# A change to a kernel

A Trainium2 kernel in raw Bass. Each change is traced through the code before it is run; then its result is given, and at the end why.

## The inputs

From the reference program:

~~~python
kernel_name = 'mk_adaln_attn_ffn_d2_seqx_r8_344e35'
~~~

The reference program's inputs, by name, type and shape:

~~~text
x: float32 [8, 128, 128]
cond_1024: float32 [8, 128]
L0_cond_router_W: float32 [256, 8]
L0_cond_router_bias: float32 [8]
L0_cond_w1: float32 [128, 256]
L0_cond_w3: float32 [128, 256]
L0_cond_w2: float32 [256, 128]
L0_cond_W1e: float32 [8, 128, 128]
L0_cond_W2e: float32 [8, 128, 128]
L0_attn_Win_f: float32 [512, 128]
L0_attn_convw_f: float32 [256, 4]
L0_attn_convb_f: float32 [256]
L0_attn_Wx_f: float32 [72, 256]
L0_attn_Wdt_f: float32 [256, 8]
L0_attn_bdt_f: float32 [256]
L0_attn_Alog_f: float32 [256, 32]
L0_attn_Dp_f: float32 [256]
L0_attn_Wout_f: float32 [128, 256]
L0_attn_ln_g_f: float32 [128]
L0_attn_ln_b_f: float32 [128]
L0_attn_Win_b: float32 [512, 128]
L0_attn_convw_b: float32 [256, 4]
L0_attn_convb_b: float32 [256]
L0_attn_Wx_b: float32 [72, 256]
L0_attn_Wdt_b: float32 [256, 8]
L0_attn_bdt_b: float32 [256]
L0_attn_Alog_b: float32 [256, 32]
L0_attn_Dp_b: float32 [256]
L0_attn_Wout_b: float32 [128, 256]
L0_attn_ln_g_b: float32 [128]
L0_attn_ln_b_b: float32 [128]
L0_attn_Wfuse: float32 [128, 256]
L0_attn_bfuse: float32 [128]
L0_cond2_Wx: float32 [128, 128]
L0_cond2_Wh: float32 [128, 128]
L0_cond2_b: float32 [128]
L0_ffn_weight: float32 [128, 128]
L1_cond_Wx: float32 [128, 512]
L1_cond_Wh: float32 [128, 512]
L1_cond_b: float32 [512]
L1_attn_Wr: float32 [128, 128]
L1_attn_Wk: float32 [128, 128]
L1_attn_Wv: float32 [128, 128]
L1_attn_Wo: float32 [128, 128]
L1_attn_decay: float32 [128]
L1_attn_ln_w: float32 [128]
L1_cond2_W1: float32 [128, 128]
L1_cond2_b1: float32 [128]
L1_cond2_W2: float32 [128, 128]
L1_cond2_b2: float32 [128]
L1_ffn_Wr: float32 [128, 8]
L1_ffn_router_bias: float32 [8]
L1_ffn_Wg: float32 [4, 128, 64]
L1_ffn_Wu: float32 [4, 128, 64]
L1_ffn_Wd: float32 [4, 64, 128]
L1_ffn_conv_w: float32 [4, 1, 128]
L1_ffn_conv_b: float32 [128]
~~~

## The kernel

This version passes the check below. Parts that the changes do not touch are left out, as marked.

~~~python
from contextlib import ExitStack
import concourse.bass as bass
from concourse import mybir
F32 = mybir.dt.float32
BF16 = mybir.dt.bfloat16
F16 = mybir.dt.float16
U32 = mybir.dt.uint32
ALU = mybir.AluOpType
ACT = mybir.ActivationFunctionType
AX_X = mybir.AxisListType.X
B, T, D = 8, 128, 128
N = B * T
HALF = N // 2
HB = B // 2
DI, NS, DC, DR = 256, 32, 4, 8
HS, E = 256, 8
G4 = 4
CH = 8
NCH = T // CH
CHB = CH * B
PT = 16
PW, PIECES = PT * B, T // PT
# ... lines 23 to 28 left out
def columns(parts):
    at, place = 0, {}
    for name, width in parts:
# ... lines 32 to 34 left out
MAMBA = [("WinuT", DI), ("WinzT", DI), ("taps", DC * DI), ("WxBD", 2 * BD), ("WxC", 2 * 3 * NS), ("WdtP", DI),
         ("WoutT", 2 * D), ("Alog", 2 * NS), ("convb", 2), ("bdt", 2), ("Dp", 2), ("ln_g", 1), ("ln_b", 1)]
PACK0, W0 = columns([("xT", N), ("condT", B), ("RWx", E), ("RWt", E), ("rbias", E), ("decay", 1),
                     ("w1", HS), ("w3", HS), ("w2", HS), ("W1e", E * 128), ("W2e", E * 128)])
PACK1, W1 = columns([(f"{n}_{d}", w) for d in "fb" for n, w in MAMBA]
                    + [("WfT", 2 * D), ("bfuse", 1), ("WxR", D), ("WhR", D), ("bR", 1), ("WqT", D),
                       ("WxL", 4 * D), ("WhL", 4 * D), ("bL", D), ("WrT", D), ("WkT", D), ("WvT", D),
                       ("WoT", D), ("ln_w", 1), ("C1T", D), ("C2T", D), ("cb1", 1), ("cb2", 1),
                       ("fWr", E), ("frb", E), ("Wg", 256), ("Wu", 256), ("Wd", 256), ("fcw", DC), ("fcb", 1)])
CONF, WF = columns([("iota8", E), ("ident", 128), ("mean", 128), ("iotat", T), ("gate_lift", 1)])
CONB, WB = columns([("identb", 128), ("pick8", E * 128), ("less_mid", 3 * NS), ("less_lo", 3 * NS), ("pick46", 128),
                    ("gate_rows", G4 * CHB), ("pickpair", 256), ("pick32", NS * 128)])
def build(nc, pack0, pack1, conf, conb, rows, out):
    ctx = ExitStack()
    with ctx:
        scopes = [ctx]
        def sb(name, shape, dt=F32):
            return scopes[-1].enter_context(nc.sbuf_tensor(name, shape, dt))
        def sem(name):
            return ctx.enter_context(nc.semaphore(name))
# ... lines 55 to 58 left out
        PS = ctx.enter_context(nc.psum_tensor("PS", [128, 8, 512], F32))
        def w(name):
            for src, place in ((p0, PACK0), (p1, PACK1), (cf, CONF), (cb, CONB)):
                if name in place:
                    a, b = place[name]
                    return src[:, a:b]
            raise KeyError(name)
        xT = w("xT")
        condT = w("condT")
        ident = w("ident")
        meanw = w("mean")
        pick32 = w("pick32")
        PADT = DC - 1 + T
        uin = [sb("uin_f", [128, B, PADT]), sb("uin_r", [128, B, PADT])]
        lnout = [sb("ln_fwd", [128, HALF]), sb("ln_bwd", [128, HALF])]
# ... lines 74 to 80 stand in the diff
        bLs = sb("bLs", [96, D])
        brest = sb("brest", [96, D])
        bmid = sb("bmid", [96, D], BF16)
        bL3 = sb("bL3", [96, D], BF16)
        Wh3 = sb("Wh3", [128, 3, 4 * D], BF16)
        Wx3 = p0[:, PACK0["w1"][0]:PACK0["w2"][1]].bitcast(BF16).rearrange("p (i n) -> p i n", i=3)
        wrest = sb("wrest", [128, 4 * D])
# ... lines 88 to 90 left out
        keep = sb("keep", [128, PW])
# ... lines 92 to 94 left out
        WoC = sb("WoC", [128, 2, 2, D])
        WfG = sb("WfG", [128, 2, D])
        bF = sb("bF", [128, 1])
        class Router:
            def __init__(self, name):
# ... lines 100 to 112 left out
                self.parts = sb(name + "_parts", [128, 8, 3 * E], BF16)
                self.gT = sb(name + "_gT", [3 * E, N], BF16)
                self.logits = sem(name + "_logits")
                self.scored = sem(name + "_scored")
                self.step = sem(name + "_step")
                self.turned = sem(name + "_turned")
                self.gates = sem(name + "_gates")
# ... lines 120 to 123 left out
            def dve(self, eng, bias, bank, multiply, consts):
                done = [0]
                def after(ins):
                    done[0] += 1
                    ins.then_inc(self.step, 1)
                    eng.wait_ge(self.step, done[0])
                eng.wait_ge(self.scored, 1)
                after(eng.tensor_tensor(self.sel[:, :, :], self.s[:, :, :],
                                        bias.unsqueeze(1).to_broadcast([128, 8, E]), ALU.add))
# ... lines 133 to 140 left out
                after(eng.tensor_copy(self.idf[:, :, :], self.idx[:, :, 0:2]))
                eng.wait_ge(consts, 16)
                iota = w("iota8").unsqueeze(1).unsqueeze(1).to_broadcast([128, 8, 2, E])
                after(eng.tensor_tensor(self.hot[:, :, :, :], iota,
                                        self.idf[:, :, :].unsqueeze(3).to_broadcast([128, 8, 2, E]), ALU.is_equal))
                after(eng.tensor_tensor(self.mask[:, :, :], self.hot[:, :, 0, :], self.hot[:, :, 1, :], ALU.add))
                after(eng.tensor_tensor(self.ss[:, :, :], self.s[:, :, :], self.mask[:, :, :], ALU.mult))
                after(eng.tensor_reduce(self.den[:, :], self.ss[:, :, :], AX_X, ALU.add))
                after(eng.tensor_scalar(self.rec[:, :], self.den[:, :], 1e-9, None, ALU.add))
                after(eng.reciprocal(self.rec[:, :], self.rec[:, :]))
                after(eng.tensor_scalar(self.flag[:, :], self.den[:, :], 1e-9, None, ALU.is_gt))
                after(eng.tensor_tensor(self.rec[:, :], self.rec[:, :], self.flag[:, :], ALU.mult))
                after(eng.tensor_scalar(self.flag[:, :], self.flag[:, :], -0.5, 0.5, ALU.mult, ALU.add))
                after(eng.tensor_tensor(self.comb[:, :, :], self.ss[:, :, :],
                                        self.rec[:, :].unsqueeze(2).to_broadcast([128, 8, E]), ALU.mult))
                after(eng.tensor_tensor(self.mask[:, :, :], self.mask[:, :, :],
                                        self.flag[:, :].unsqueeze(2).to_broadcast([128, 8, E]), ALU.mult))
                after(eng.tensor_tensor(self.comb[:, :, :], self.comb[:, :, :], self.mask[:, :, :], ALU.add))
                multiply(0)
                after(eng.tensor_copy(self.parts[:, :, 0:E], self.comb[:, :, :]))
                after(eng.tensor_tensor(self.rest[:, :, :], self.comb[:, :, :], self.parts[:, :, 0:E], ALU.subtract))
                after(eng.tensor_copy(self.parts[:, :, E:2 * E], self.rest[:, :, :]))
                after(eng.tensor_tensor(self.parts[:, :, 2 * E:3 * E], self.rest[:, :, :],
                                        self.parts[:, :, E:2 * E], ALU.subtract))
# ... lines 165 to 168 left out
            def pe_turn(self, eng, bank):
# ... lines 170 to 172 left out
                for t in range(8):
                    mm = eng.transpose(turned[:, t * 128:(t + 1) * 128], self.parts[:, t, :], w("identb"))
                mm.then_inc(self.turned, 1)
        loads = ("tokens", "routing", "shared", "experts", "consts", "weights", "picks")
        loaded = {name: sem("loaded_" + name) for name in loads}
        prep_act = sem("prep_act")
        prep_dve = sem("prep_dve")
        prep_pe = sem("prep_pe")
        prep_pool = sem("prep_pool")
        f_mwo = sem("prep_wout_sums")
        pads = sem("pads")
        absw = sb("absw", [128, D])
# ... lines 185 to 191 stand in the diff
        gate = sb("gate", [128, B])
        c2t = sb("c2t", [128, B])
        c2v = sb("c2v", [128, B])
        cb12 = sb("cb12", [128, 2])
        prep_c2h = sem("prep_c2h")
        ones = sb("ones_", [128, 128])
        cw = sb("cond_weights", [128, B, E])
        f_cond = sem("cond_weighted")
# ... lines 200 to 218 left out
        rows_out = sem("rows_out")
        f_u, f_th, f_v, f_uc, f_zp, f_tz, f_z, f_bc, f_dtr, f_part, f_sub, f_dtp, f_spv, f_abs, f_e, f_ln, f_q, \
            f_dt, f_dtu, f_far = (sem("front_" + n) for n in (
                "u", "th", "v", "uc", "zp", "tz", "z", "bc", "dtr", "part", "sub", "dtp", "spv", "abs", "e", "ln", "q",
                "dt", "dtu", "far"))
        f_rest, f_max = sem("front_rest"), sem("front_max")
        k_yz, k_o, k_sq, k_cen, k_var, k_rstd, k_n, k_fuse, k_x1 = (
            sem("back_" + n) for n in ("yz", "o", "sq", "cen", "var", "rstd", "n", "fuse", "x1"))
# ... lines 227 to 231 left out
        def pos(eng, s, v):
            if v > 0:
                eng.wait_ge(s, v)
# ... lines 235 to 238 left out
        def side_pe(eng, m, cb, cf):
            X = turn_bank(cf, m)
            if cf is not None:
                th, d = divmod(cf, 2)
                tag = "fb"[d]
                if m < 2 * DC + 1 and m != DC:
# ... lines 245 to 259 left out
                    mm = eng.matmul(X, w("taps_" + tag)[:, k * DI + h * 128:k * DI + (h + 1) * 128],
                                    uin[d][:, th * HB:(th + 1) * HB, k:k + T], start=(k == 0), stop=(k == DC - 1))
                    if k == DC - 1:
                        mm.then_inc(f_u, 1)
# ... lines 264 to 273 left out
                elif m in (10, 11, 19, 20):
# ... lines 275 to 280 left out
                    mm = eng.matmul(X[0:width, :], w(name + tag)[:, h * width:(h + 1) * width], uc[:, cf % 2, h, :],
                                    start=(h == 0), stop=(h == 1), skip_group_check=True)
                    if h:
                        mm.then_inc(f_bc, 1)
                elif m in (21, 22):
                    i = m - 21
                    eng.wait_ge(f_part, 3 * cf + i + 1)
                    eng.matmul(X[0:96, :], w(("less_mid", "less_lo")[i])[0:96, :], bc3[:, cf % 2, :],
                               start=False, stop=True, skip_group_check=True).then_inc(f_sub, 1)
# ... lines 290 to 297 left out
            if cb is not None:
                if m in (23, 24):
# ... lines 300 to 309 left out
                    mm = eng.matmul(X, WoC[:, cb % 2, h, :], yz[:, h, :], start=(h == 0), stop=(h == 1))
                    if h:
                        mm.then_inc(k_o, 1)
                elif m == 25:
                    eng.wait_ge(k_sq, cb + 1)
                    eng.wait_ge(k_cen, cb + 1)
                    eng.matmul(X, meanw, sq[:, :], start=True, stop=True).then_inc(k_var, 1)
                elif m in (29, 30) and cb % 2 == 1:
# ... lines 318 to 321 left out
                    mm = eng.matmul(X, WfG[:, i, :], lnout[i][:, :], start=(i == 0), stop=(i == 1))
                    if i:
                        mm.then_inc(k_fuse, 1)
        def side_act(eng, m, cb, cf):
            X = turn_bank(cf, m)
            if cf is not None:
# ... lines 328 to 330 left out
                elif m in (3, 8):
# ... lines 332 to 334 left out
                    eng.activation(th_[:, h, :], X, ACT.Tanh, scale=0.5, bias=cbh[:, d, h:h + 1]).then_inc(f_th, 1)
                    eng.wait_ge(f_th, 2 * cf + h + 1)
                    eng.activation(th_[:, h, :], th_[:, h, :], ACT.Identity, bias=eps[:, 2:3]).then_inc(f_v, 1)
                elif m in (15, 17):
# ... lines 339 to 341 left out
                    eng.activation(th_[:, h, :], X, ACT.Tanh, scale=0.5).then_inc(f_tz, 1)
# ... lines 343 to 356 left out
                elif m in (13, 14):
# ... lines 358 to 360 left out
                    eng.activation(spv[:, h, :], X, ACT.Identity, bias=col("bdt", d, h)).then_inc(f_spv, 1)
# ... lines 362 to 371 left out
            if cf is not None and m == 19:
                for h in range(2):
                    eng.wait_ge(f_e, 2 * cf + h + 1)
                    pos(eng, f_dt, cf)
                    eng.activation(spq[:, h, :], spe[:, h, :], ACT.Identity, bias=eps[:, 2:3]).then_inc(f_q, 1)
# ... lines 377 to 380 left out
            if cf is not None and m in (20, 21):
                h = m - 20
                eng.wait_ge(f_e, 2 * cf + 2)
                eng.activation(spl[:, h, :], spe[:, h, :], ACT.Ln, bias=eps[:, 2:3]).then_inc(f_ln, 1)
            if cb is not None:
# ... lines 386 to 390 left out
                elif m == 25:
                    eng.wait_ge(k_var, cb + 1)
                    eng.activation(sd[:, :], X, ACT.Ln, bias=eps[:, 0:1]).then_inc(k_rstd, 1)
# ... lines 394 to 463 left out
        m_a, m_b, m_act, m_mul, m_acc, m_in, m_rev = (sem("moe_" + n)
# ... lines 465 to 476 left out
        def load_inputs(eng):
# ... lines 478 to 485 left out
            load(p1, pack1, PACK1, "WinuT_f", "fcb", "weights")
# ... lines 487 to 489 left out
        def moe_pool(eng):
# ... lines 491 to 500 left out
            def did(ins):
                nonlocal n
                n += 1
                ins.then_inc(prep_pool, 1)
            def after(ins):
                did(ins)
                eng.wait_ge(prep_pool, n)
            eng.wait_ge(loaded["weights"], 16)
            eng.wait_ge(loaded["consts"], 16)
            for d, tag in enumerate("fb"):
                taps = w("taps_" + tag).rearrange("p (k i) -> p k i", i=DI)
                did(eng.tensor_tensor(taps, taps, w("WinuT_" + tag).unsqueeze(1).to_broadcast([128, DC, DI]),
                                      ALU.mult))
                wxb = w("WxBD_" + tag).rearrange("p (h r) -> p h r", r=BD)
                did(eng.tensor_scalar(wxb[:, :, 0:NS], wxb[:, :, 0:NS], 0.25, None, ALU.mult))
                did(eng.tensor_scalar(wxb[:, :, NS:], wxb[:, :, NS:], 0.5, None, ALU.mult))
                did(eng.tensor_scalar(w("WxC_" + tag), w("WxC_" + tag), 0.5, None, ALU.mult))
                for h in range(2):
                    did(eng.tensor_scalar(diagD[:, d, h, :], ident, col("Dp", d, h), 0.5, ALU.mult, ALU.mult))
                    did(eng.tensor_scalar(cbh[:, d, h:h + 1], col("convb", d, h), 0.5, None, ALU.mult))
            for q, name in enumerate(("cb1", "cb2")):
                did(eng.tensor_scalar(cb12[:, q:q + 1], w(name), 0.5, None, ALU.mult))
            for d, tag in enumerate("fb"):
                did(eng.tensor_scalar(WfG[:, d, :], w("WfT")[:, d * 128:(d + 1) * 128], col("ln_g", d, 0), None,
                                      ALU.mult))
                for h in range(2):
                    eng.wait_ge(prep_dve, 3)
                    did(eng.tensor_scalar(WoC[:, d, h, :], w("WoutT_" + tag)[:, h * 128:(h + 1) * 128], 0.5,
                                          mwo[:, d, h:h + 1], ALU.mult, ALU.add))
            for th in range(2):
                if th:
                    L = 3 * D
                    did(eng.tensor_scalar(WxLs[:, 0:L], w("WxL")[:, 0:L], LIFT / 2, None, ALU.mult))
                    did(eng.tensor_scalar(WxLs[:, L:], w("WxL")[:, L:], LIFT, None, ALU.mult))
                    did(eng.tensor_scalar(WhLs[:, 0:L], w("WhL")[:, 0:L], 0.5, None, ALU.mult))
                    after(eng.tensor_copy(WhLs[:, L:], w("WhL")[:, L:]))
                    after(eng.tensor_scalar(bLs[:, :], w("bL")[0:96, :], w("gate_lift")[0:96, :], None, ALU.mult))
                    after(eng.tensor_copy(bL3[:, :], bLs[:, :]))
                    after(eng.tensor_tensor(brest[:, :], bLs[:, :], bL3[:, :], ALU.subtract))
                    after(eng.tensor_copy(bmid[:, :], brest[:, :]))
                    after(eng.tensor_copy(bL3[32:64, :], bmid[32:64, :]))
                    after(eng.tensor_tensor(bL3[64:96, :], brest[64:96, :], bmid[64:96, :], ALU.subtract))
                    did(eng.tensor_scalar(H0[:, :], condT, LIFT, None, ALU.mult))
# ... lines 544 to 555 stand in the diff
        def moe_pe(eng):
            eng.wait_ge(pads, 1)
            eng.wait_ge(f_cond, 1)
            eng.matmul(PS[:, 0, 0:8 * E], ones[:, :], cw[:, :, :], start=True, stop=False,
                       skip_group_check=True)
            for t in range(8):
                mm = eng.matmul(PS[:, 0, t * E:(t + 1) * E], xT[:, t * 128:(t + 1) * 128], w("RWx"),
                                start=False, stop=True, skip_group_check=True)
            mm.then_inc(r0.logits, 1)
            def accumulate(j):
# ... lines 566 to 568 left out
                eng.matmul(PS[:, 6 + th, :], wt, mS[:, j % 2, :], start=(j == first[th]),
                           stop=(j == last[th]), skip_group_check=True).then_inc(m_acc, 1)
            def prepare(j):
                if j == PREP:
                    eng.wait_ge(loaded["weights"], 16)
                    eng.wait_ge(loaded["consts"], 16)
                    eng.wait_ge(r0.gates, 1)
                    eng.matmul(PS[:, 1, 0:B], w("C1T"), condT, start=True, stop=True, skip_group_check=True)
                    for i in range(2):
                        mm = eng.matmul(PS[:, 1, 16:17], w("WfT")[:, i * 128:(i + 1) * 128], col("ln_b", i, 0),
                                        start=(i == 0), stop=(i == 1), skip_group_check=True)
                    mm.then_inc(prep_pe, 1)
                elif j == PREP + 2:
                    eng.wait_ge(prep_dve, 2)
                    eng.wait_ge(prep_act, 8)
                    eng.matmul(PS[:, 1, 24:25], ones[:, :], asum[:, :], start=True, stop=True,
                               skip_group_check=True)
                    eng.wait_ge(prep_c2h, 1)
                    eng.matmul(PS[:, 1, 8:8 + B], w("C2T"), c2h[:, :], start=True, stop=True,
                               skip_group_check=True).then_inc(prep_pe, 1)
# ... lines 589 to 615 left out
        def moe_act(eng):
            def prepare(j):
                if j == PREP:
                    eng.wait_ge(loaded["weights"], 16)
                    eng.wait_ge(loaded["consts"], 16)
                    eng.activation(absw[:, :], w("WqT"), ACT.Abs).then_inc(prep_act, 1)
# ... lines 622 to 629 left out
                elif j == PREP + 1:
# ... lines 631 to 634 left out
                    eng.activation(c2v[:, :], PS[:, 1, 0:B], ACT.Identity, bias=w("cb1"))\
                       .then_inc(prep_act, 1)
                elif j == PREP + 3:
                    eng.wait_ge(prep_pe, 2)
                    eng.activation(gate[:, :], PS[:, 1, 8:8 + B], ACT.Tanh, scale=0.25, bias=cb12[:, 1:2])\
                       .then_inc(prep_act, 1)
                    eng.activation(bF[:, :], PS[:, 1, 16:17], ACT.Identity, bias=w("bfuse")).then_inc(prep_act, 1)
                    eng.activation(qscale[:, :], PS[:, 1, 24:25], ACT.Copy, scale=1.0 / (D * D))\
# ... lines 643 to 654 left out
        def moe_dve(eng):
# ... lines 656 to 663 left out
            def did(ins):
                nonlocal n
                n += 1
                ins.then_inc(prep_dve, 1)
            def after(ins):
                did(ins)
                eng.wait_ge(prep_dve, n)
            def prepare():
                eng.wait_ge(prep_act, 2)
                did(eng.tensor_scalar(sgd[:, :], sgd[:, :], 1e-7, None, ALU.max))
                did(eng.tensor_reduce(asum[:, :], absw[:, :], AX_X, ALU.add))
                for d, tag in enumerate("fb"):
                    eng.tensor_reduce(mwo[:, d, :], w("WoutT_" + tag).rearrange("p (h e) -> p h e", e=D), AX_X,
                                      ALU.add).then_inc(f_mwo, 1)
                eng.wait_ge(f_mwo, 2)
                did(eng.tensor_scalar(mwo[:, :, :], mwo[:, :, :], -0.5 / D, None, ALU.mult))
                eng.wait_ge(prep_act, 4)
                did(eng.tensor_scalar(Aneg[:, :, :], Aneg[:, :, :], -1.0, None, ALU.mult))
                eng.wait_ge(prep_act, 6)
                after(eng.tensor_scalar(dinv[:, :], dscale[:, :], 1e-10, None, ALU.max))
                did(eng.reciprocal(dinv[:, :], dinv[:, :]))
            def prepare_gate():
                eng.wait_ge(prep_act, 8)
                eng.scalar_tensor_tensor(c2h[:, :], c2t[:, :], 1.0, c2v[:, :], ALU.add, ALU.mult)\
                   .then_inc(prep_c2h, 1)
            def prepare_rest():
                eng.wait_ge(prep_act, 11)
                did(eng.tensor_scalar(g1[:, :], gate[:, :], 0.5, 1.5, ALU.mult, ALU.add))
# ... lines 692 to 700 stand in the diff
                                  None, ALU.mult).then_inc(m_in, 1)
            eng.wait_ge(loaded["tokens"], 16)
            eng.tensor_tensor(cw[:, :, :], condT.unsqueeze(2).to_broadcast([128, B, E]),
                              w("RWt").unsqueeze(1).to_broadcast([128, B, E]), ALU.mult).then_inc(f_cond, 1)
            r0.dve(eng, w("rbias"), 1, multiply, loaded["consts"])
            for j in range(3, len(units)):
                multiply(j)
                if j == PREP:
                    eng.wait_ge(loaded["weights"], 16)
# ... lines 710 to 729 left out
        b_in = [sem(f"rows_b{i}") for i in range(4)]
        c_in = [sem(f"rows_c{i}") for i in range(2)]
        s_c, s_da, s_dbu, s_h, s_hv, s_hp, s_y = (sem("scan_" + n) for n in ("c", "dA", "dBu", "h", "hC", "hC_pool", "y"))
# ... lines 733 to 747 left out
        with nc.Block() as block:
# ... lines 749 to 772 left out
            def _(eng):
# ... lines 774 to 782 left out
                def add_y(g):
# ... lines 784 to 791 left out
                    for h in range(2):
                        eng.matmul(PS[:, YB[h], :], ident, hC[g % RING][:, h, :], start=False, stop=(n == NS - 1),
                                   skip_group_check=True).then_inc(s_y, 1)
# ... lines 795 to 831 left out
            def _(eng):
# ... lines 833 to 842 left out
                def product(g):
# ... lines 844 to 846 left out
                    pos(eng, s_y, 2 * (g - 2))
# ... lines 848 to 860 left out
            def _(eng):
                moe_dve(eng)
                def product(g):
# ... lines 864 to 866 left out
                    pos(eng, s_y, 2 * (g - 2))
# ... lines 868 to 892 left out
                gated(PASSES - 1)
                for m in range(SLOTS):
                    side_dve(eng, m, PASSES - 1, None)
        scopes.pop().close()
        scopes.pop().close()
        hr = sb("hr", [128, N])
        x2 = sb("x2", [128, N])
# ... lines 900 to 905 stand in the diff
        vv = sb("vv", [128, 2, B])
        oo = sb("oo", [128, B])
        tc = sb("tc", [128, B])
        r_mm, r_h, r_ffn, r_x2 = (sem("rnn_" + n) for n in ("mm", "h", "ffn", "x2"))
        l_mm, l_g, l_v, l_c, l_o, l_t, l_h, l_hi, l_lo = (
            sem("lstm_" + n) for n in ("mm", "g", "v", "c", "o", "t", "h", "hi", "lo"))
        RB, LB, FB = (0, 1), (2, 3), 4
# ... lines 913 to 918 stand in the diff
        PAD = (DC - 1) * B
        x3 = sb("x3", [128, N])
        vp = sb("vp", [128, PAD + N])
        res = sb("res", [128, N])
        def pair(name, shape, dt=F32):
            return [sb(f"{name}{i}", shape, dt) for i in range(2)]
        rr, kk, kv, kvs, cum, st, yy, sq2, rb, at, cva, cvb, m46, m7 = (
            pair("tail_" + n, [128, PW]) for n in (
                "r", "k", "kv", "kvs", "cum", "state", "y", "sq", "rstd", "attn", "conv", "tap", "pass", "relu"))
        var, lf, rs, nt, nu = (pair("tail_" + n, [128, 1]) for n in ("var", "lf", "rs", "nt", "nu"))
# ... lines 929 to 933 left out
        gT2 = pair("tail_gT", [3 * E, PW], BF16)
        tg, m1_, m3_ = (pair("tail_" + n, [128, 2 * PW]) for n in ("tg", "gu", "gated"))
        t_kv, t_r, t_k, t_v, t_kvs, t_car, t_cum, t_st, t_yy, t_sq, t_ms, t_n, t_y0, t_o, t_rb, t_at, t_x3, t_vv = (
            sem("tail_" + n) for n in ("kv_mm", "r", "k", "kv", "kvs", "carry", "cum", "state", "y", "sq", "ms",
                                       "newton", "guess", "wo", "rb", "attn", "x3", "v"))
        t_lg, t_tl, t_rt, t_tr, t_gT, t_gu, t_tg, t_m1, t_m2, t_pick, t_m3, t_acc, t_cv, t_pass, t_sum, t_res = (
            sem("tail_" + n) for n in ("logits", "tl", "route", "turned", "gT", "gu", "tg", "m1", "m2", "pick", "m3",
                                       "acc", "conv", "pass", "sum", "res"))
        t_dn, t_pass46, v_pad = sem("tail_den"), sem("tail_pass46"), sem("v_pad")
        stored = sem("stored")
        AB4, AB5, AB6, AB7 = (PS[:, i, :] for i in (4, 5, 6, 7))
        NEWTON, ROUTE = 11, 13
        def tail_at(part, eng, t):
            for p in range(PIECES):
                k = t - PT * (p + 1)
                if 0 <= k < TAIL:
                    part(eng, p, k)
# ... lines 951 to 954 left out
        def tail_pe(eng, p, k):
            i, S = p % 2, slice(p * PW, (p + 1) * PW)
            V = slice(PAD + p * PW, PAD + (p + 1) * PW)
            if k in (0, 1, 2):
                if k == 0:
                    eng.wait_ge(l_h, (p + 1) * PT)
                    pos(eng, t_at, p)
                elif k == 1:
                    eng.wait_ge(t_r, p + 1)
                else:
                    eng.wait_ge(t_k, p + 1)
                eng.matmul(AB5[:, k * PW:(k + 1) * PW], w(("WrT", "WkT", "WvT")[k]), Hs[:, S], start=True, stop=True,
# ... lines 967 to 974 stand in the diff
                eng.matmul(AB5[:, 0:PW], w("WoT"), yy[i][:, :], start=True, stop=True, skip_group_check=True)
            elif k == 14:
                eng.wait_ge(t_n, NEWTON * (p + 1))
                eng.matmul(AB5[:, PW:2 * PW], rs[i][:, :].to_broadcast([128, 128]), ident, start=True, stop=True,
                           skip_group_check=True).then_inc(t_o, 1)
            elif k == 17:
                eng.wait_ge(t_vv, p + 1)
                eng.matmul(AB4[:, 136:136 + E], vp[:, V], w("fWr"), start=True, stop=True, skip_group_check=True)\
                   .then_inc(t_lg, 1)
            elif 19 <= k < 23:
                q = k - 19
                pos(eng, t_res, p)
                wt = w("Wg" if q < 2 else "Wu")[:, q % 2 * 128:(q % 2 + 1) * 128]
                mm = eng.matmul(AB7[:, q * PW:(q + 1) * PW], wt, vp[:, V], start=True, stop=True, skip_group_check=True)
                if q == 3:
                    mm.then_inc(t_gu, 1)
# ... lines 991 to 993 left out
            elif k == 26:
                eng.wait_ge(t_gT, p + 1)
                pos(eng, t_pass, p)
                for q, sel in enumerate((w("pickpair")[0:3 * E, 0:128], w("pickpair")[0:3 * E, 128:256],
                                         w("pick46")[0:3 * E, :], w("pick8")[0:3 * E, 7 * 128:8 * 128])):
                    mm = eng.matmul(AB6[:, q * PW:(q + 1) * PW], sel, gT2[i][:, :], start=True, stop=True,
                                    skip_group_check=True)
                mm.then_inc(t_pick, 1)
            elif k == 31:
                eng.wait_ge(t_m3, p + 1)
                for q in range(2):
                    mm = eng.matmul(AB7[:, 0:PW], w("Wd")[:, q * 128:(q + 1) * 128], m3_[i][:, q * PW:(q + 1) * PW],
                                    start=(q == 0), stop=(q == 1), skip_group_check=True)
                mm.then_inc(t_acc, 1)
        def tail_act(eng, p, k):
            i = p % 2
            if k == 0:
                eng.wait_ge(t_kv, 3 * p + 1)
                eng.activation(rr[i][:, :], AB5[:, 0:PW], ACT.Tanh, scale=0.5 / LIFT).then_inc(t_r, 1)
            elif k == 1:
                eng.wait_ge(t_kv, 3 * p + 2)
                eng.activation(kk[i][:, :], AB5[:, PW:2 * PW], ACT.Copy, scale=1.0 / (LIFT * LIFT)).then_inc(t_k, 1)
            elif k == 8:
                eng.wait_ge(t_yy, p + 1)
                eng.activation(sq2[i][:, :], yy[i][:, :], ACT.Square).then_inc(t_sq, 1)
            elif k == 11:
                eng.wait_ge(t_n, NEWTON * p + 2)
                eng.activation(rs[i][:, :], lf[i][:, :], ACT.Exp, scale=-0.5 * LN2 / 2 ** 23, bias=eps[:, 1:2])\
                   .then_inc(t_y0, 1)
            elif k == 14:
                eng.wait_ge(t_o, p + 1)
                eng.activation(rb[i][:, :], AB5[:, PW:2 * PW], ACT.Copy).then_inc(t_rb, 1)
            elif k == 17:
                eng.wait_ge(t_lg, p + 1)
                eng.activation(tl[i][:, :], AB4[:, 136:136 + E], ACT.Tanh, scale=0.5).then_inc(t_tl, 1)
            elif k == 22:
                eng.wait_ge(t_gu, p + 1)
                eng.activation(tg[i][:, :], AB7[:, 0:2 * PW], ACT.Tanh, scale=0.5).then_inc(t_tg, 1)
            elif k == 25:
                eng.wait_ge(t_tr, p + 1)
                eng.activation(gT2[i][:, :], PS[0:3 * E, 4, 192:256].bitcast(BF16), ACT.Copy).then_inc(t_gT, 1)
# ... lines 1035 to 1038 left out
        def tail_dve_slot(eng, p, k):
            i = p % 2
            V = slice(PAD + p * PW, PAD + (p + 1) * PW)
            def newton(n, ins):
                ins.then_inc(t_n, 1)
                eng.wait_ge(t_n, NEWTON * p + n)
# ... lines 1045 to 1047 left out
            if k == 2:
                eng.wait_ge(t_kv, 3 * p + 3)
                eng.wait_ge(t_k, p + 1)
                eng.tensor_tensor(kv[i][:, :], kk[i][:, :], AB5[:, 2 * PW:3 * PW], ALU.mult).then_inc(t_v, 1)
# ... lines 1052 to 1056 left out
            elif k == 5:
                pos(eng, t_car, p)
                eng.tensor_tensor_scan(cum[i][:, :], keep[:, :], kvs[i][:, :], 0.0, ALU.mult, ALU.add)\
                   .then_inc(t_cum, 1)
            elif k == 7:
                eng.wait_ge(t_st, p + 1)
                eng.scalar_tensor_tensor(tb(yy[i][:, :]), tb(rr[i][:, :]), 1.0, bt(st[i][:, :]), ALU.add, ALU.mult)\
# ... lines 1064 to 1070 stand in the diff
                eng.wait_ge(t_y0, p + 1)
                newton(n + 1, eng.scalar_tensor_tensor(nt[i][:, :], rs[i][:, :], var[i][:, 0:1], rs[i][:, :],
                                                       ALU.mult, ALU.mult))
                newton(n + 2, eng.tensor_scalar(nu[i][:, :], nt[i][:, :], -0.5, 1.5, ALU.mult, ALU.add))
                newton(n + 3, eng.tensor_tensor(rs[i][:, :], rs[i][:, :], nu[i][:, :], ALU.mult))
            elif k == 14:
                eng.wait_ge(t_rb, p + 1)
                eng.tensor_tensor(at[i][:, :], rb[i][:, :], AB5[:, 0:PW], ALU.mult).then_inc(t_at, 1)
# ... lines 1079 to 1101 left out
            elif k == 22:
                route(11, eng.tensor_tensor(rest2[i][:, :], cb2_[i][:, :], parts2[i][:, 0:E], ALU.subtract))
                route(12, eng.tensor_copy(parts2[i][:, E:2 * E], rest2[i][:, :]))
                route(13, eng.tensor_tensor(parts2[i][:, 2 * E:], rest2[i][:, :], parts2[i][:, E:2 * E],
                                            ALU.subtract))
            elif k == 24:
                eng.wait_ge(t_tg, p + 1)
                eng.scalar_tensor_tensor(m1_[i][:, :], tg[i][:, :], 1.0, AB7[:, 0:2 * PW], ALU.add, ALU.mult)\
                   .then_inc(t_m1, 1)
            elif k == 27:
                eng.wait_ge(t_m1, p + 1)
                eng.tensor_tensor(m1_[i][:, :], m1_[i][:, :], AB7[:, 2 * PW:], ALU.mult).then_inc(t_m2, 1)
            elif k == 30:
                eng.wait_ge(t_m2, p + 1)
                eng.wait_ge(t_pick, p + 1)
                eng.tensor_tensor(m3_[i][:, :], m1_[i][:, :], AB6[:, 0:2 * PW], ALU.mult).then_inc(t_m3, 1)
            elif k == 31:
                eng.tensor_tensor(m46[i][:, :], vp[:, V], AB6[:, 2 * PW:3 * PW], ALU.mult).then_inc(t_pass46, 1)
                eng.scalar_tensor_tensor(m7[i][:, :], vp[:, V], 0.0, AB6[:, 3 * PW:], ALU.max, ALU.mult)\
                   .then_inc(t_pass, 1)
            elif k == 32:
                eng.wait_ge(t_sum, 2 * p + 2)
                eng.wait_ge(t_acc, p + 1)
                eng.tensor_tensor(res[:, p * PW:(p + 1) * PW], cva[i][:, :], AB7[:, 0:PW], ALU.add).then_inc(t_res, 1)
        def tail_chain(eng, p, k):
            i, S = p % 2, slice(p * PW, (p + 1) * PW)
            V = slice(PAD + p * PW, PAD + (p + 1) * PW)
            ts = slice(p * PT, (p + 1) * PT)
# ... lines 1130 to 1137 left out
            elif k == 15:
                eng.wait_ge(t_at, p + 1)
                eng.tensor_tensor(x3[:, S], x2[:, S], at[i][:, :], ALU.add).then_inc(t_x3, 1)
# ... lines 1141 to 1151 left out
        def tail_pool(eng, p, k):
            i, S = p % 2, slice(p * PW, (p + 1) * PW)
# ... lines 1154 to 1158 left out
            if k == 17:
                n = 8 * p
                def did(ins):
                    nonlocal n
                    n += 1
                    ins.then_inc(t_cv, 1)
                    eng.wait_ge(t_cv, n)
                def tap(dst, q, second):
                    src, by = vp[:, p * PW + q * B:(p + 1) * PW + q * B], p1[:, a0 + q:a0 + q + 1]
# ... lines 1168 to 1170 left out
                eng.wait_ge(v_pad, 1)
                eng.wait_ge(t_vv, p + 1)
                did(tap(cva, 0, w("fcb")))
                for q in range(1, DC):
                    did(tap(cvb, q, None))
                    did(eng.tensor_tensor(cva[i][:, :], cva[i][:, :], cvb[i][:, :], ALU.add))
                did(eng.tensor_tensor(cva[i][:, :], cva[i][:, :], x3[:, S], ALU.add))
# ... lines 1178 to 1201 stand in the diff
                    eng.wait_ge(r_x2, c + 1)
                    if c >= 2:
                        eng.wait_ge(l_g, (c - 1) * CH)
                    eng.matmul(gates(c), bL3[0:BR, :], w("gate_rows")[0:BR, :], start=True, stop=False,
                               skip_group_check=True)
                def preload_gates(c, part):
                    if part == 0:
                        eng.wait_ge(x_up, 2 * c + 1)
                    elif part == 1:
# ... lines 1211 to 1213 left out
                    x = xp[:, c % 2, part, :].rearrange("p (s b) -> p s b", b=B)
                    for i in range(3 - part):
                        for g in range(G4):
                            mm = eng.matmul(gates(c).rearrange("p (s g b) -> p s g b", g=G4, b=B)[:, :, g, :],
                                            Wx3[:, i, g * 128:(g + 1) * 128], x, start=False, stop=False,
                                            skip_group_check=True)
                    if part == 2:
                        mm.then_inc(x_used, 1)
                def lstm_step(t):
                    c, s = divmod(t, CH)
                    def into(g):
                        return gates(c)[:, (s * G4 + g) * B:(s * G4 + g + 1) * B]
                    if t == 0:
                        for g in range(G4):
                            mm = eng.matmul(into(g), WhLs[:, g * 128:(g + 1) * 128], H0[:, :], start=False,
                                            stop=True, skip_group_check=True)
                    else:
                        for part, ready, weights in ((0, l_hi, (0, 1, 2)), (1, l_lo, (0, 1))):
                            eng.wait_ge(ready, t)
                            for i in weights:
                                for g in range(G4):
                                    mm = eng.matmul(into(g), Wh3[:, i, g * 128:(g + 1) * 128],
# ... lines 1236 to 1242 stand in the diff
                            lstm_step((c - LAG) * CH + s)
                        if c < NCH:
                            rnn_step(c * CH + s)
                        if 1 <= c <= NCH:
                            if s == 0:
                                ternary(c - 1)
                            elif s == 1:
# ... lines 1250 to 1257 stand in the diff
                    tail_at(tail_pe, eng, t)
            @block.scalar
            def _(eng):
                for c in range(NCH + LAG):
                    for s in range(CH):
                        if c >= LAG:
                            t = (c - LAG) * CH + s
                            eng.wait_ge(l_mm, t + 1)
                            if t >= 2:
                                eng.wait_ge(l_h, t - 1)
                            eng.activation(gt[:, t % 2, 0:G4, :],
                                           PS[:, LB[c % 2], s * G4 * B:(s + 1) * G4 * B]
                                           .rearrange("p (g b) -> p g b", b=B), ACT.Tanh, scale=1.0 / LIFT)\
                               .then_inc(l_g, 1)
# ... lines 1272 to 1283 stand in the diff
                                pos(eng, x_used, c - 2)
                                src = x2[:, (c - 1) * CHB:c * CHB]
                            else:
                                eng.wait_ge(x_down, 2 * c - 1)
                                src = xrest[:, :]
                            eng.activation(xp[:, (c - 1) % 2, s - 1, :], src, ACT.Copy).then_inc(x_up, 1)
                        if c >= LAG:
                            t = (c - LAG) * CH + s
# ... lines 1292 to 1295 left out
            def _(eng):
                eng.memset(gt[:, 0, 4, :], 0.0).then_inc(l_c, 1)
                for c in range(NCH + LAG):
                    for s in range(CH):
                        if c >= LAG:
                            t = (c - LAG) * CH + s
# ... lines 1302 to 1312 left out
                               .then_inc(l_o, 1)
                            eng.wait_ge(l_o, t + 1)
                            eng.wait_ge(l_t, t + 1)
                            eng.tensor_tensor(hp[:, t % 2, 0, :], oo[:, :], tc[:, :], ALU.mult).then_inc(l_hi, 1)
                            eng.tensor_tensor(Hs[:, t * B:(t + 1) * B], oo[:, :], tc[:, :], ALU.mult)\
                               .then_inc(l_h, 1)
                            eng.wait_ge(l_hi, t + 1)
# ... lines 1320 to 1329 stand in the diff
                                              ALU.subtract).then_inc(x_down, 1)
                        if s == 2 and 1 <= c <= NCH:
                            eng.wait_ge(x_up, 2 * c)
                            eng.tensor_tensor(xp[:, (c - 1) % 2, 2, :], xrest[:, :], xp[:, (c - 1) % 2, 1, :],
                                              ALU.subtract).then_inc(x_down, 1)
                        if c >= LAG:
                            tail_at(tail_dve, eng, (c - LAG) * CH + s)
# ... lines 1337 to 1343 left out
            def _(eng):
                for p in range(PIECES):
                    eng.wait_ge(t_res, p + 1)
                    eng.dma_start(out[:, p * PW:(p + 1) * PW], res[:, p * PW:(p + 1) * PW]).then_inc(stored, 16)
                eng.wait_ge(stored, 16 * PIECES)
def kernel(**inputs):
# ... lines 1350 to 1354 left out
    def packed(place, width, parts):
        a = np.zeros((128, width), np.float32)
        for name, v in parts.items():
# ... lines 1358 to 1371 left out
    m0 = {
        "xT": x["x"].reshape(N, D).T, "condT": x["cond_1024"].T,
        "RWx": x["L0_cond_router_W"][0:D], "RWt": x["L0_cond_router_W"][D:], "rbias": row128(x["L0_cond_router_bias"]),
# ... lines 1375 to 1432 left out
~~~

## The check

Each version is built for the chip and then run in the instruction-level simulator with its race detector on. The run must end, and the outputs must be finite and agree with the reference within bounds. A version can fail by a data race, a semaphore race, a deadlock, NaN or inf, wrong values, a read of memory that it has not written, or a refusal by the build. The simulator fills memory that was never written with NaN and refuses most reads of bytes that still belong to an earlier tile.

## Change 1, to the kernel above

~~~diff
--- before.py
+++ after.py
@@ -74,7 +74,8 @@
         x1 = sb("x1", [128, N])
         Aneg = sb("Aneg", [128, 2, 2 * NS])
         diagD = sb("diagD", [128, 2, 2, 128])
-        wq = sb("wq", [128, D])
+        wq = sb("wq", [128, D], BF16)
+        Wr3 = sb("Wr3", [128, 3, D], BF16)
         g1 = sb("g1", [128, B])
         WxLs = sb("WxLs", [128, 4 * D])
         WhLs = sb("WhLs", [128, 4 * D])
@@ -185,7 +186,7 @@
         asum = sb("asum", [128, 1])
         qscale = sb("qscale", [128, 1])
         qthr = sb("qthr", [128, 2])
-        qneg = sb("qneg", [128, D])
+        qneg, qpos = (sb("q" + n, [128, D], BF16) for n in ("neg", "pos"))
         sgd = sb("sgd", [128, 1])
         ldec = sb("ldec", [128, 1])
         c2h = sb("c2h", [128, B])
@@ -544,12 +545,12 @@
                     did(eng.tensor_scalar(w("WoT"), w("WoT"), w("ln_w"), None, ALU.mult))
                     did(eng.tensor_scalar(w("Wd"), w("Wd"), 0.5, None, ALU.mult))
                     did(eng.tensor_scalar(bias2[:, :], w("frb"), 2.0, None, ALU.mult))
-                    for whole, parts in ((WhLs, Wh3), (WxLs, Wx3)):
+                    for whole, parts, n_ in ((WhLs, Wh3, 4 * D), (WxLs, Wx3, 4 * D), (w("WhR"), Wr3, D)):
                         for i in range(3):
                             left = whole if i == 0 else wrest
-                            after(eng.tensor_copy(parts[:, i, :], left[:, :]))
+                            after(eng.tensor_copy(parts[:, i, :], left[:, 0:n_]))
                             if i < 2:
-                                after(eng.tensor_tensor(wrest[:, :], left[:, :], parts[:, i, :], ALU.subtract))
+                                after(eng.tensor_tensor(wrest[:, 0:n_], left[:, 0:n_], parts[:, i, :], ALU.subtract))
                 eng.wait_ge(m_in, th + 1)
                 eng.tensor_copy(uin[1][:, th * HB:(th + 1) * HB, DC - 1:],
                                 uin[0][:, th * HB:(th + 1) * HB, :DC - 2:-1]).then_inc(m_rev, 1)
@@ -692,9 +693,9 @@
                 after(eng.tensor_scalar(qscale[:, :], qscale[:, :], 1e-5, None, ALU.max))
                 did(eng.tensor_scalar(qthr[:, 0:1], qscale[:, :], 0.5, None, ALU.mult))
                 after(eng.tensor_scalar(qthr[:, 1:2], qscale[:, :], -0.5, None, ALU.mult))
-                did(eng.tensor_scalar(wq[:, :], w("WqT"), qthr[:, 0:1], qscale[:, 0:1], ALU.is_gt, ALU.mult))
-                after(eng.tensor_scalar(qneg[:, :], w("WqT"), qthr[:, 1:2], qscale[:, 0:1], ALU.is_lt, ALU.mult))
-                did(eng.tensor_tensor(wq[:, :], wq[:, :], qneg[:, :], ALU.subtract))
+                did(eng.tensor_scalar(qneg[:, :], w("WqT"), qthr[:, 1:2], None, ALU.is_lt))
+                after(eng.tensor_scalar(qpos[:, :], w("WqT"), qthr[:, 0:1], None, ALU.is_gt))
+                did(eng.tensor_tensor(wq[:, :], qpos[:, :], qneg[:, :], ALU.subtract))
             def done(th):
                 eng.wait_ge(m_acc, last[th] + 1)
                 eng.tensor_scalar(uin[0][:, th * HB:(th + 1) * HB, DC - 1:], seqs(PS[:, 6 + th, :]), 1.0 / 3.0,
@@ -900,6 +901,8 @@
         Hs = sb("Hs", [128, N])
         hp = sb("hp", [128, 2, 2, B], F16)
         xp = sb("xp", [128, 2, 3, CHB], BF16)
+        hq = sb("hq", [128, 2, N], F16)
+        r_hi, r_lo = sem("rnn_hi"), sem("rnn_lo")
         xrest = sb("xrest", [128, CHB])
         x_up, x_down, x_used = sem("x2_parts_act"), sem("x2_parts_dve"), sem("x2_parts_used")
         gt = sb("gt", [128, 2, 5, B])
@@ -913,6 +916,8 @@
         BR = 64 + G4
         LAG = 2
         l_cp = sem("lstm_cell_psum")
+        def recur(t):
+            return PS[:, RB[t % 2], t // 2 * B:(t // 2 + 1) * B]
         def cell(c):
             return PS[:, LB[c % 2], G4 * CHB:G4 * CHB + B]
         TAIL, AFTER = 33, 33
@@ -967,8 +972,7 @@
                            skip_group_check=True).then_inc(t_kv, 1)
             elif k == 9:
                 eng.wait_ge(t_sq, p + 1)
-                pos(eng, t_gT, p)
-                eng.matmul(AB4[:, 128:129], sq2[i][:, :], meanw[:, 0:1], start=True, stop=True,
+                eng.matmul(AB5[:, 3 * PW:3 * PW + 1], sq2[i][:, :], meanw[:, 0:1], start=True, stop=True,
                            skip_group_check=True).then_inc(t_ms, 1)
             elif k == 13:
                 eng.wait_ge(t_v, p + 1)
@@ -1064,7 +1068,7 @@
                    .then_inc(t_yy, 1)
             elif k == 10:
                 eng.wait_ge(t_ms, p + 1)
-                newton(1, eng.tensor_scalar(var[i][:, :], AB4[:, 128:129], 4e-6, None, ALU.add))
+                newton(1, eng.tensor_scalar(var[i][:, :], AB5[:, 3 * PW:3 * PW + 1], 4e-6, None, ALU.add))
                 newton(2, eng.tensor_copy(lf[i][:, :], var[i][:, :].bitcast(U32)))
             elif k in (11, 12, 13):
                 n = 3 * (k - 11) + 2
@@ -1178,24 +1182,33 @@
         with nc.Block() as block:
             @block.tensor
             def _(eng):
-                def preload_rnn(c):
-                    if c >= 2:
-                        eng.wait_ge(r_h, (c - 1) * CH)
-                    eng.matmul(PS[:, RB[c % 2], 0:CHB], w("WxR"), x1[:, c * CHB:(c + 1) * CHB], start=True,
-                               stop=False, skip_group_check=True)
+                def preload_rnn(c, odd):
+                    if c:
+                        eng.wait_ge(r_h, c * CH - 2 + (1 - odd))
+                    x = x1[:, c * CHB:(c + 1) * CHB].rearrange("p (s k b) -> p s k b", k=2, b=B)[:, :, odd, :]
+                    eng.matmul(PS[:, RB[odd], c * CHB // 2:(c + 1) * CHB // 2].rearrange("p (s b) -> p s b", b=B),
+                               w("WxR"), x, start=(c == 0), stop=False, skip_group_check=True)
                 def rnn_step(t):
                     c, s = divmod(t, CH)
-                    if t:
-                        eng.wait_ge(r_h, t)
-                    eng.matmul(PS[:, RB[c % 2], s * B:(s + 1) * B], w("WhR"),
-                               hr[:, (t - 1) * B:t * B] if t else condT, start=False, stop=True,
-                               skip_group_check=True).then_inc(r_mm, 1)
+                    into = recur(t)
+                    if t == 0:
+                        eng.matmul(into, w("WhR"), condT, start=False, stop=True, skip_group_check=True)\
+                           .then_inc(r_mm, 1)
+                        return
+                    for part, ready, weights in ((0, r_hi, 3), (1, r_lo, 2)):
+                        eng.wait_ge(ready, t)
+                        for i in range(weights):
+                            mm = eng.matmul(into, Wr3[:, i, :], hq[:, part, (t - 1) * B:t * B], start=False, stop=True,
+                                            skip_group_check=True)
+                    mm.then_inc(r_mm, 1)
                 def ternary(c):
-                    eng.wait_ge(r_h, (c + 1) * CH)
+                    eng.wait_ge(r_lo, (c + 1) * CH)
                     if c:
                         eng.wait_ge(r_x2, c)
-                    eng.matmul(PS[:, FB, 0:CHB], wq[:, :], hr[:, c * CHB:(c + 1) * CHB], start=True, stop=True)\
-                       .then_inc(r_ffn, 1)
+                    for part in range(2):
+                        mm = eng.matmul(PS[:, FB, 0:CHB], wq[:, :], hq[:, part, c * CHB:(c + 1) * CHB],
+                                        start=(part == 0), stop=(part == 1))
+                    mm.then_inc(r_ffn, 1)
                 def gates(c):
                     return PS[:, LB[c % 2], 0:G4 * CHB]
                 def preload_bias(c):
@@ -1236,7 +1249,8 @@
                                                     hp[:, (t - 1) % 2, part, :], start=False, stop=True,
                                                     skip_group_check=True)
                     mm.then_inc(l_mm, 1)
-                preload_rnn(0)
+                preload_rnn(0, 0)
+                preload_rnn(0, 1)
                 for c in range(NCH + LAG):
                     for s in range(CH):
                         if c >= LAG:
@@ -1250,8 +1264,8 @@
                                 preload_bias(c - 1)
                             elif 3 <= s <= 5:
                                 preload_gates(c - 1, s - 3)
-                        if s == CH - 2 and c + 1 < NCH:
-                            preload_rnn(c + 1)
+                        if s >= CH - 2 and c + 1 < NCH:
+                            preload_rnn(c + 1, CH - 1 - s)
                         if c >= LAG:
                             tail_at(tail_pe, eng, (c - LAG) * CH + s)
                 for t in range(T, T + AFTER):
@@ -1272,12 +1286,16 @@
                         if c < NCH:
                             t = c * CH + s
                             eng.wait_ge(r_mm, t + 1)
-                            eng.activation(hr[:, t * B:(t + 1) * B], PS[:, RB[c % 2], s * B:(s + 1) * B], ACT.Tanh,
-                                           bias=w("bR")).then_inc(r_h, 1)
+                            eng.activation(hq[:, 0, t * B:(t + 1) * B], recur(t), ACT.Tanh,
+                                           bias=w("bR")).then_inc(r_hi, 1)
                         if c >= LAG:
                             t = (c - LAG) * CH + s
                             eng.wait_ge(l_cp, t + 1)
                             eng.activation(tc[:, :], cell(c), ACT.Tanh, scale=0.5).then_inc(l_t, 1)
+                        if c < NCH:
+                            t = c * CH + s
+                            eng.activation(hr[:, t * B:(t + 1) * B], recur(t), ACT.Tanh,
+                                           bias=w("bR")).then_inc(r_h, 1)
                         if 1 <= c <= NCH and s in (1, 2):
                             if s == 1:
                                 eng.wait_ge(r_x2, c)
@@ -1320,10 +1338,16 @@
                             eng.wait_ge(l_h, t + 1)
                             eng.tensor_tensor(hp[:, t % 2, 1, :], Hs[:, t * B:(t + 1) * B], hp[:, t % 2, 0, :],
                                               ALU.subtract).then_inc(l_lo, 1)
+                        if c < NCH:
+                            span = slice((c * CH + s) * B, (c * CH + s + 1) * B)
+                            eng.wait_ge(r_h, c * CH + s + 1)
+                            eng.tensor_tensor(hq[:, 1, span], hr[:, span], hq[:, 0, span], ALU.subtract)\
+                               .then_inc(r_lo, 1)
                         if s == 0 and 1 <= c <= NCH:
                             span = slice((c - 1) * CHB, c * CHB)
                             eng.wait_ge(r_ffn, c)
-                            eng.tensor_tensor(x2[:, span], x1[:, span], PS[:, FB, 0:CHB], ALU.add).then_inc(r_x2, 1)
+                            eng.scalar_tensor_tensor(x2[:, span], PS[:, FB, 0:CHB], qscale[:, 0:1], x1[:, span],
+                                                     ALU.mult, ALU.add).then_inc(r_x2, 1)
                         if s == 1 and 1 <= c <= NCH:
                             eng.wait_ge(x_up, 2 * c - 1)
                             eng.tensor_tensor(xrest[:, :], x2[:, (c - 1) * CHB:c * CHB], xp[:, (c - 1) % 2, 0, :],
~~~

### Trace

1. The diff in order.
 - wq becomes BF16, and Wr3 [128,3,128] BF16 is added.
 - qneg and qpos become BF16.
 - The Pool split loop gains (w("WhR"), Wr3, D), and wrest is sliced to n_.
 - DVE builds wq from two 0/1 masks. qscale leaves wq.
 - hq [128,2,1024] F16 and the semaphores r_hi and r_lo are added.
 - recur(t) is bank t%2, columns t//2*8 onward.
 - Tail k=9 writes AB5 column 384 instead of AB4 column 128 and drops pos(t_gT, p). DVE k=10 reads the new place.
 - preload_rnn, rnn_step and ternary are rewritten on PE, and the preload calls move.
 - ACT writes hq part 0, then hr after tc.
 - DVE writes hq part 1, and x2 applies qscale.

2. Weight split. For WhR, i=0 copies 128 columns to Wr3[:,0], and wrest[:,0:128] takes the rest. i=1 copies wrest and then subtracts in place. i=2 copies the last rest. Every instruction is in `after`, so each is waited for. `wrest` was last read by the Wx3 copy, also in `after`. Every byte of Wr3 is written before the later block's PE reads.

3. Ternary weights. qneg and qpos are 0/1, exact in BF16. `did(qneg)` then `after(qpos)` waits prep_dve to n, which covers both increments before the subtraction. The values -1, 0 and 1 are exact, and x2 = PSUM*qscale + x1 restores the scale. The operands are one PSUM tensor, one [P,1] scalar and one SBUF tensor, which is legal. The F16 moving operand beside BF16 weights has the same form as hp with Wh3.

4. recur geometry. t=0: bank 0, columns 0:8. t=1: bank 1, columns 0:8. t=127: bank 1, 63*8=504 to 512, the end of the bank. preload c=15 covers columns 480:512 with 4 steps of 8. Its x view picks steps of parity `odd`, matching t//2.

5. Written bits. start=True only at c=0 clears the whole bank's bits (the Trainium skill's PSUM page). At c=1 columns 32:64 still have clear bits, so the matmul overwrites and sets them, and later steps accumulate. No second start clears a live group.

6. Do preloads collide with ACT reads of the same bank? At c=0, s=6 the call is preload_rnn(1,1), waiting r_h >= 6: hr(5), the last odd read so far, is done, and step 7 is not yet issued. At s=7 preload_rnn(1,0) waits r_h >= 7, so hr(6) is done. A middle chunk shifts by 8c, and the last preload, c=15, waits 118 then 119. Both close.

7. Does rnn_step(t) write bank t%2 while hr(t-2) reads it? Step t-1 already waited r_lo >= t-1. DVE makes that increment after r_h >= t-1, which is hr(t-2). The bank of hr(t-1) is the other one. Closed.

8. hq ordering. DVE reads hq part 0 after r_h >= t+1, and ACT issues hq(t) before hr(t). The skill calls ACT's queue strict FIFO, so the later completion covers the earlier one. ternary waits r_lo >= 8(c+1). The last needs r_lo >= 128, reached at t=127. ACT's r_h does not depend on r_lo of the same t, so no cycle forms: r_mm(t) needs r_hi and r_lo of t-1, both made in slot t-1.

9. Tail move: the write at k=9. Bank 5 readers before it are ACT k=0 and k=1 (t_r, t_k waited) and DVE k=2. DVE's kv read comes ahead of t_yy, hence ahead of t_sq, which k=9 waits for. The preceding piece's reads of bank 5 end at t_at, waited for at k=0. The dropped t_gT wait guarded bank 4, which k=9 no longer writes. Column 384 lies beyond the three 128-column products. The write closes.

10. Tail move: the read at k=10. DVE waits t_ms and reads `AB5[:, 3 * PW:3 * PW + 1]`. The next PE write to bank 5 is k=13: `eng.wait_ge(t_v, p + 1)` then the matmul of WoT into `AB5[:, 0:PW]`. t_v comes from DVE's k=2, not from k=10. The column ranges differ, but the bank and all four quadrants are the same. Is the pair ordered some other way?

11. Pieces 0 to 6. For p=0, k=13 is slot t=29. lstm_step(29) on PE waits l_lo >= 29, raised in DVE's slot 28. DVE had passed slot 26 (k=10) and waited for newton(1) inside it. The pair is ordered. For p=6, k=13 is t=125, still below T=128, and the same chain holds.

12. Piece 7. k=t-128, so k=9 is t=137, k=10 is t=138 and k=13 is t=141. These run in `for t in range(T, T + AFTER)`, past the last lstm_step, so no l_lo wait stands between. What else does PE wait for from t=137 to t=141? Piece 6 has k=26 at t=138, with t_gT >= 7 (ACT, piece 6's transposed gates) and t_pass >= 6 (an older piece). Piece 6's k=27 to k=29 have no PE branch in the printed lines; k=31 comes at t=143. Piece 7's k=13 waits t_v >= 8, already met before t_yy. None of these follows DVE's read of column 384.

13. So PE may issue the WoT matmul into bank 5 while DVE, released by t_ms, reads bank 5. The first PE wait that would cover it, t_n at k=14, stands after the WoT matmul. Before the change the read was in bank 4, and t_v was enough for bank 5's own reader. The PSUM page states that a TensorE write and a VectorE read of one bank and quadrant collide even on disjoint columns, and asks for guarding by bank.

14. Weighing. The recurrence's split banks, written bits and waits close by steps 5 to 8, and the values stay near fp32. The uncovered place is piece 7's pair, k=10 read against k=13 write in bank 5, with no happens-before edge. The existing waits on t_r at k=1 and t_k at k=2, between disjoint columns of that bank, serve this same bank rule. The forecast is a race report as a PSUM bank conflict near the end of the run; the chance of passing lies in the check not covering disjoint columns.

Verdict before the run: it fails with a data race (chance of passing: 12 in 100).

### Result

The version failed with a data race.

~~~text
PsumBankConflict: PSUM bank conflict (core 0): DVE READ(PS) and the earlier PE WRITE(PS) both use PSUM bank 5, partitions 0-31, and nothing orders them: the earlier instruction is PE instruction #4299 and engine DVE is only synchronized with PE instructions through #4294.
Prior Instruction I-8480 :  PE Matmult wait:S[tail_kv]>=8 out=[dt.float32@PS_set+2560:[[4096, 128], [1, 128]]] in=[dt.float32@tail_y1_set:[[128, 128], [1, 128]], dt.float32@p1_set+7090:[[8266, 128], [1, 128]]] start_tensor_calc=True stop_tensor_calc=True tile_size=(128, 128) tile_position=(0, 0) 
Current Instruction I-12460 : DVE TensorScalarPtr wait:S[tail_ms]>=8 out=[dt.float32@tail_var1_set:[[1, 128], [1, 1]]] in=[dt.float32@PS_set+2944:[[4096, 128], [1, 1]], 0.000004] op0=AluOpType.add reverse0=False op1=AluOpType.bypass reverse1=False apply_transpose=False is_tensor_scalar_addr=False is_scalar_tensor_tensor=False is_tensor_tensor_scan=False negate_second_output=False  update:S[tail_newton]++1
~~~

## Trying a fix

Steps 10 to 13 found it: DVE's I-12460 (`tail_ms` >= 8, piece 7) reads bank 5 unordered against PE's I-8480, the WoT matmul. A repair must make k=13 wait for that read's own increment, `NEWTON * p + 1` of `t_n`; this keeps the moved column.

~~~diff
--- before.py
+++ after.py
@@ -977,4 +977,5 @@
             elif k == 13:
                 eng.wait_ge(t_v, p + 1)
+                eng.wait_ge(t_n, NEWTON * p + 1)
                 eng.matmul(AB5[:, 0:PW], w("WoT"), yy[i][:, :], start=True, stop=True, skip_group_check=True)
             elif k == 14:
~~~

`newton(1, ...)` is the column-384 read and brings `t_n` to 11p + 1, so the WoT matmul now follows it in every piece. DVE waits for each increment before the next, so later increments cannot race with this wait. DVE's k=10 needs only PE's k=9, issued earlier, so no cycle forms. The remaining risk is wrong values in the new split or ternary arithmetic, not yet compared; steps 2 to 5 make that small. Chance of passing: 92 in 100.

The patched version passed the check.

The check confirms that the pair is ordered in all eight pieces and that the changed arithmetic stays within bounds; the patched version was not run on a chip. The patch cures the fault and gives up the overlap of piece 7's WoT matmul with the read. "DVE's k=10 needs only PE's k=9" is too narrow: DVE must also pass the waits of its earlier slots, none of which needs this matmul. "A repair must make k=13 wait for that read's own increment" is too strict: any wait before the matmul that is ordered after the read would do, as the `l_lo` chain does for pieces 0 to 6.

## Why change 1 failed

The rule that decides comes from the Trainium skill's PSUM page: a PE write and a DVE read of one bank and quadrant must be ordered, even on disjoint columns. Before the change the mean-square read used bank 4, so `t_v` was enough for bank 5. On a chip, a real overlap raises `PSUM_COLLISION` and mostly gives the reader wrong data; whether the two would meet in time was not run.

The trace in hindsight. The forecast was right, and by the real cause. Steps 10 to 13 decided it, and they hold: they took the pair from the code, showed what orders pieces 0 to 6 and found nothing that orders piece 7. The message confirms the bank, both columns (0 and 384) and the piece, since both waits are for 8.

Step 14's doubt whether the check covers disjoint columns is settled: it does. The patched version also supports the closures in steps 2 to 8, as it keeps those edits unchanged and passes.

To carry over. When a small PSUM result moves to another bank, check that the moved write and the moved read are each ordered, directly or through a chain of waits, against every access that another engine makes to the same quadrants of the new bank, even to other columns. Repeat the check for the last pieces, after the loop whose waits ordered the earlier ones has ended.
